# A change to a kernel

A Trainium2 kernel in Tile for eight cores. Each change is traced through the code before it is run; then its result is given, and at the end why.

## The inputs

From the reference program:

~~~python
kernel_name = 'mk_seq_preln_d1_jaxref_r8_008e20'
~~~

The reference program's inputs, by name, type and shape, before any split over the cores:

~~~text
L0_attn_x: bfloat16 [32, 256, 128]
L0_attn_W_in: bfloat16 [512, 128]
L0_attn_conv_w: bfloat16 [256, 1, 4]
L0_attn_conv_b: bfloat16 [256]
L0_attn_W_gate: bfloat16 [96, 256]
L0_attn_W_delta: bfloat16 [256, 64]
L0_attn_delta_bias: bfloat16 [256]
L0_attn_A_log: bfloat16 [256, 16]
L0_attn_D: bfloat16 [256]
L0_attn_W_out: bfloat16 [128, 256]
L0_ffn_gate_w: bfloat16 [8, 128]
L0_ffn_w_gate: bfloat16 [8, 128, 176]
L0_ffn_w_up: bfloat16 [8, 128, 176]
L0_ffn_w_down: bfloat16 [8, 176, 128]
L0_ffn_sw_gate: bfloat16 [128, 352]
L0_ffn_sw_up: bfloat16 [128, 352]
L0_ffn_sw_down: bfloat16 [352, 128]
~~~

## The kernel

This version passes the check below.

~~~python
import numpy as np
import ml_dtypes
import concourse.bass as bass
from concourse import mybir
from concourse.kernels.custom_comms.mesh import tile_mesh_allgather_device
ALU = mybir.AluOpType
AF = mybir.ActivationFunctionType
BF = mybir.dt.bfloat16
F32 = mybir.dt.float32
AX = mybir.AxisListType.X
CORES = ("core_a", "core_b", "hbm")
GROUPS = [list(range(8))]
H2 = 2
NG = 2
S = 16
E = 8
FE = 176
NF = E * FE
NSH = 352
def input_shard_spec():
    return {"L0_attn_x": (CORES, None, None)}
def kernel(tc, ins, outs):
    nc = tc.nc
    out = outs[0][:, :, :]
    V, G, A, PE, SP = nc.vector, nc.gpsimd, nc.scalar, nc.tensor, nc.sync
    I = {k[3:]: v[(slice(None),) * len(v.shape)] for k, v in ins.items()}
    x_d = I["attn_x"]
    cst = np.zeros((128, 192), np.float32)
    cst[:, :128] = np.eye(128)
    cst[:, 128:] = np.tile(np.eye(64), (2, 1))
    cst_d = nc.inline_tensor(cst.astype(ml_dtypes.bfloat16), name="cst")
    with (
        tc.tile_pool(name="w", bufs=1) as wp,
        tc.tile_pool(name="act", bufs=1) as ap,
        tc.tile_pool(name="rot", bufs=2) as rp,
        tc.tile_pool(name="dr", bufs=1, space=bass.MemoryType.DRAM) as dp,
        tc.tile_pool(name="psx", bufs=2, space=bass.MemoryType.PSUM) as px,
        tc.tile_pool(name="psm", bufs=3, space=bass.MemoryType.PSUM) as pm,
        tc.tile_pool(name="psy", bufs=1, space=bass.MemoryType.PSUM) as py,
    ):
        def mm_bank(name, dt=F32, cols=512):
            return pm.tile([128, cols], dt, name=name, tag="mm")
        xt = [wp.tile([128, 4, 128], BF, name=f"x{g}") for g in range(NG)]
        xgd = x_d.rearrange("n (t b) d -> (n t) (b d)", b=4)
        cs = wp.tile([128, 192], BF, name="cs")
        ident = cs[:, :128]
        win = wp.tile([128, 4, 128], BF, name="win")
        cw = wp.tile([128, 2, 4], BF, name="cw")
        wg_ = wp.tile([96, 256], BF, name="wgate")
        wd_ = wp.tile([128, 2, 64], BF, name="wdelta")
        cols = wp.tile([128, 3, 2], BF, name="cols")
        alog = wp.tile([128, 2, S], BF, name="alog")
        wo_ = wp.tile([128, 256], BF, name="wout")
        gw_ = wp.tile([8, 128], BF, name="gw")
        SP.dma_start(out=xt[0][:].rearrange("p b d -> p (b d)"), in_=xgd[:128])
        A.dma_start(out=cs[:], in_=cst_d[:, :])
        SP.dma_start(out=win[:], in_=I["attn_W_in"].rearrange("(a p) d -> p a d", p=128))
        A.dma_start(out=cw[:], in_=I["attn_conv_w"].rearrange("(a p) o k -> p a (o k)", p=128))
        SP.dma_start(out=alog[:], in_=I["attn_A_log"].rearrange("(a p) s -> p a s", p=128))
        SP.dma_start(out=xt[1][:].rearrange("p b d -> p (b d)"), in_=xgd[128:])
        SP.dma_start(out=wg_[:], in_=I["attn_W_gate"])
        SP.dma_start(out=wd_[:], in_=I["attn_W_delta"].rearrange("(a p) r -> p a r", p=128))
        SP.dma_start(out=gw_[:], in_=I["ffn_gate_w"])
        SP.dma_start(out=wo_[:], in_=I["attn_W_out"])
        for i, nm_ in enumerate(("attn_conv_b", "attn_delta_bias", "attn_D")):
            G.dma_start(out=cols[:, i], in_=I[nm_].rearrange("(a p) -> p a", p=128))
        xr = wp.tile([128, 4, 2, 128], BF, name="xr")
        wg = wp.tile([128, 14 * 128], BF, name="wg")
        wu = wp.tile([128, 14 * 128], BF, name="wu")
        wdn = wp.tile([128, 14, 128], BF, name="wdn")
        def load_late():
            SP.dma_start(out=xr[:].rearrange("p n c d -> p n (c d)"), in_=x_d.rearrange("n (t c) d -> t n (c d)", c=2))
            SP.dma_start(out=wu[:, :NF].rearrange("d (e f) -> d e f", e=E),
                         in_=I["ffn_w_up"].rearrange("e d f -> d e f"))
            SP.dma_start(out=wu[:, NF:NF + NSH], in_=I["ffn_sw_up"])
            for j in range(11):
                for e, z in segs[j]:
                    if z is not None:
                        lo = max(128 * j, e * FE)
                        hi = min(128 * j + 128, (e + 1) * FE)
                        SP.dma_start(out=wuz[:, z, lo - 128 * j:hi - 128 * j],
                                     in_=I["ffn_w_up"][e, :, lo - e * FE:hi - e * FE])
            SP.dma_start(out=wg[:, :NF].rearrange("d (e f) -> d e f", e=E),
                         in_=I["ffn_w_gate"].rearrange("e d f -> d e f"))
            SP.dma_start(out=wg[:, NF:NF + NSH], in_=I["ffn_sw_gate"])
            SP.dma_start(out=wdn[:, :11, :], in_=I["ffn_w_down"].rearrange("e f d -> (e f) d")
                         .rearrange("(j p) d -> p j d", p=128))
            SP.dma_start(out=wdn[:, 11:13, :], in_=I["ffn_sw_down"][:256].rearrange("(j p) d -> p j d", p=128))
            SP.dma_start(out=wdn[:96, 13, :], in_=I["ffn_sw_down"][256:])
        xnT = [ap.tile([128, 2, 259], BF, name=f"xnT{g}") for g in range(NG)]
        u = [ap.tile([128, 2, 2, 256], BF, name=f"u{g}") for g in range(NG)]
        so = [ap.tile([128, 2, 2, 256], BF, name=f"so{g}") for g in range(NG)]
        dl = [ap.tile([128, 2, 2, 256], BF, name=f"dl{g}") for g in range(NG)]
        du = [ap.tile([128, 2, 2, 256], BF, name=f"du{g}") for g in range(NG)]
        duT = [ap.tile([128, 4, 2, 128], BF, name=f"duT{g}") for g in range(NG)]
        dgb = [ap.tile([128, 4, S, 64], BF, name=f"dgb{g}") for g in range(NG)]
        cbc = [ap.tile([128, 2, S, 256], BF, name=f"cbc{g}") for g in range(NG)]
        yg = [ap.tile([128, 2, 256], BF, name=f"yg{n}") for n in range(4)]
        NFB = 20
        fb = [ap.tile([128, 2, 2, 256], BF, name=f"fb{i}") for i in range(NFB)]
        bT = [ap.tile([128, 4, S], BF, name=f"bT{g}") for g in range(NG)]
        npow = wp.tile([128, 4], F32, name="npow")
        colf = wp.tile([128, 3, 2], F32, name="colf")
        wint = wp.tile([128, 4, 256], BF, name="wint")
        wot = wp.tile([128, 2, 128], BF, name="wot")
        wbc = wp.tile([128, 2, 32], BF, name="wbc")
        wz = wp.tile([128, 2, 256], BF, name="wz")
        nega = wp.tile([128, 2, S], F32, name="nega")
        ddiag = wp.tile([128, 2, 128], BF, name="ddiag")
        def ln_stats(src, nb):
            st = rp.tile([128, nb, 6], F32, name="st")
            mv = rp.tile([128, nb, 2], F32, name="mv")
            for b in range(nb):
                V.bn_stats(out=st[:, b, :], in_=src[:, b, :])
            for b in range(nb):
                V.bn_aggr(out=mv[:, b, :], in_=st[:, b, :])
            ve = rp.tile([128, nb], F32, name="ve")
            V.tensor_scalar(out=ve[:], in0=mv[:, :, 1], scalar1=1e-5, scalar2=None, op0=ALU.add)
            rs = rp.tile([128, nb], F32, name="rs")
            G.tensor_tensor(out=rs[:], in0=ve[:], in1=npow[:, :nb], op=ALU.pow)
            return mv, rs
        def normalise(dst, src, mv, rs, nb, eng):
            if eng is A:
                nm = rp.tile([128, nb], F32, name="nm")
                V.scalar_tensor_tensor(out=nm[:], in0=mv[:, :, 0], scalar=-1.0, in1=rs[:], op0=ALU.mult, op1=ALU.mult)
            for b in range(nb):
                if eng is A:
                    A.activation(dst[:, b, :], src[:, b, :], AF.Identity, scale=rs[:, b:b + 1], bias=nm[:, b:b + 1])
                else:
                    V.tensor_scalar(out=dst[:, b, :], in0=src[:, b, :], scalar1=mv[:, b, 0:1], scalar2=rs[:, b:b + 1],
                                    op0=ALU.subtract, op1=ALU.mult)
        wout = wp.tile([128, 2, 128], BF, name="woutT")
        gwc = wp.tile([128, 2, 8], BF, name="gwc")
        wog = wp.tile([128, 2, 2, 8], BF, name="wog")
        xrT = wp.tile([128, 4, 2, 128], BF, name="xrT")
        segs = []
        nsplit = 0
        for j in range(11):
            e0 = (128 * j) // FE
            e1 = (128 * j + 127) // FE
            if e0 == e1:
                segs.append([(e0, None)])
            else:
                segs.append([(e0, nsplit), (e1, nsplit + 1)])
                nsplit += 2
        wuz = wp.tile([128, nsplit, 128], BF, name="wuz")
        gh = wp.tile([8, 2, 128], BF, name="gh")
        def prep_router_rows():
            gs = wp.tile([8, 1], F32, name="gs")
            V.tensor_reduce(out=gs[:], in_=gw_[:], axis=AX, op=ALU.add)
            V.tensor_scalar(out=gs[:], in0=gs[:], scalar1=1.0 / 128, scalar2=None, op0=ALU.mult)
            gf = wp.tile([8, 128], F32, name="gf")
            V.tensor_scalar(out=gf[:], in0=gw_[:], scalar1=gs[:], scalar2=None, op0=ALU.subtract)
            V.tensor_copy(out=gh[:, 0, :], in_=gf[:])
            V.tensor_tensor(out=gh[:, 1, :], in0=gf[:], in1=gh[:, 0, :], op=ALU.subtract)
        def prep_router_T():
            pt = bank("pd", "pt1", BF)
            for i in range(2):
                PE.transpose(pt[:, 256 + 8 * i:264 + 8 * i], gh[:, i, :], ident[:8, :8])
            for a in range(2):
                PE.transpose(pt[:, a * 128:(a + 1) * 128], wo_[:, a * 128:(a + 1) * 128], ident)
            return pt
        def prep_router_evac(pt):
            V.tensor_copy(out=gwc[:], in_=pt[:, 256:272].rearrange("p (i e) -> p i e", i=2))
            V.tensor_copy(out=wout[:], in_=pt[:, :256].rearrange("p (a h) -> p a h", a=2))
        def prep_router():
            ptr = prep_router_T()
            yield
            prep_router_evac(ptr)
        def prep_late():
            pw = mm_bank("pw")
            for a in range(2):
                for i in range(2):
                    PE.matmul(pw[:, a * 8:a * 8 + 8], wo_[:, a * 128:(a + 1) * 128], gwc[:, i, :], start=(i == 0), stop=(i == 1))
            yield
            for a in range(2):
                V.tensor_copy(out=wog[:, a, 0, :], in_=pw[:, a * 8:a * 8 + 8])
            for a in range(2):
                V.tensor_tensor(out=wog[:, a, 1, :], in0=pw[:, a * 8:a * 8 + 8], in1=wog[:, a, 0, :], op=ALU.subtract)
            for n in range(4):
                px_ = mm_bank("pxr", BF, 1024)
                for c in range(2):
                    PE.transpose(px_[:, c * 128:(c + 1) * 128], xr[:, n, c, :], ident)
                A.copy(xrT[:, n].rearrange("p c t -> p (c t)"), px_[:, :256])
                yield
        def spread_b(eng, g, s0, s1, bs=range(4)):
            n = s1 - s0
            for b in bs:
                eng.tensor_tensor(out=dgb[g][:, b, s0:s1],
                                  in0=cs[:, 128:].unsqueeze(1).broadcast_to([128, n, 64]),
                                  in1=bT[g][:, b, s0:s1].unsqueeze(2).broadcast_to([128, n, 64]), op=ALU.mult)
        def quarter(t, b):
            return t.rearrange("p q (t b) -> p b (q t)", b=4)[:, b, :]
        zero = wp.tile([128, 512], BF, name="zero")
        def bank(tag, name, dt=F32):
            pool, bufs = {"mm": (pm, 3), "x": (px, 2), "y": (py, 2), "pd": (py, 1)}[tag]
            return pool.tile([128, 512 if dt is F32 else 1024], dt, name=name, tag=tag, bufs=bufs)
        after_start = []
        def input_stage():
            V.memset(zero[:], 0.0)
            V.memset(npow[:], -0.5)
            wps = bank("pd", "warm")
            def warm(n):
                for _ in range(n):
                    PE.matmul(wps[:], zero[:, :128], zero[:], start=True, stop=True)
            warm(9)
            G.memset(xnT[0][:, :, 0:3], 0.0)
            G.memset(xnT[1][:, :, 0:3], 0.0)
            for i in range(8):
                G.memset(fb[i][:, :, :, 0:1], 0.0)
            G.memset(wg[:, NF + NSH:], 0.0)
            G.memset(wu[:, NF + NSH:], 0.0)
            G.memset(wdn[96:, 13, :], 0.0)
            A.activation(nega[:], alog[:], AF.Exp)
            dmy = rp.tile([128, 1], F32, name="dmy")
            A.activation(dmy[:], zero[:, 0:1], AF.Silu)
            cwf = rp.tile([128, 2, 4], F32, name="cwf")
            dg = []
            for a in range(2):
                d_ = rp.tile([128, 2, 256], BF, name="ch", bufs=6)
                dg.append(d_[:].rearrange("p s (x h) -> p (s x) h", x=2))
            def wint_diag(a):
                for k in range(4):
                    V.tensor_scalar(out=dg[a][:, k, :], in0=ident, scalar1=cwf[:, a, k:k + 1], scalar2=None, op0=ALU.mult)
            def wint_mm(a):
                ps = bank("mm", "ps_wint")
                PE.matmul(ps[:], win[:, a, :], dg[a].rearrange("p k h -> p (k h)"), start=True, stop=True)
                return ps[:].rearrange("p (k h) -> p k h", k=4)
            tp = bank("y", "tpx", BF)
            def to_hidden_mm(g, xn):
                for b in range(4):
                    PE.transpose(tp[:, 512 * g + b * 128:512 * g + (b + 1) * 128], xn[:, b, :], ident)
            def to_hidden_evac(g, eng, b0, b1):
                eng(xnT[g][:, :, 3:].rearrange("p q (t b) -> p q b t", b=4)[:, :, b0:b1],
                    tp[:, 512 * g:512 * g + 512].rearrange("p (b q t) -> p q b t", b=4, q=2)[:, :, b0:b1])
            mv0, rs0 = ln_stats(xt[0], 4)
            V.tensor_copy(out=cwf[:], in_=cw[:])
            wint_diag(0)
            G.tensor_copy(out=colf[:], in_=cols[:])
            G.tensor_scalar(out=nega[:], in0=nega[:], scalar1=-1.0, scalar2=0.0, op0=ALU.mult, op1=ALU.add)
            pt2 = bank("y", "pt2", BF)
            for a in range(2):
                PE.transpose(pt2[:, 512 + a * 128:512 + (a + 1) * 128], win[:, 2 + a, :], ident)
            pw0 = wint_mm(0)
            A.copy(wint[:, :, 0:128], pw0)
            for a in range(2):
                PE.transpose(pt2[:64, a * 128:(a + 1) * 128], wd_[:, a, :], ident)
            for a in range(2):
                PE.transpose(pt2[:, 256 + a * 96:256 + a * 96 + 96], wg_[:, a * 128:(a + 1) * 128], ident[:96, :96])
            wdt = wp.tile([64, 256], BF, name="wdt")
            A.copy(wdt[:], pt2[:64, :256])
            xn0 = rp.tile([128, 2, 256], BF, name="hs", bufs=5)[:].rearrange("p s (x h) -> p (s x) h", x=2)
            normalise(xn0, xt[0], mv0, rs0, 4, V)
            to_hidden_mm(0, xn0)
            to_hidden_evac(0, A.copy, 0, 2)
            to_hidden_evac(0, A.copy, 2, 4)
            psd = bank("mm", "psd")
            for a in range(2):
                PE.matmul(psd[:, a * 256:(a + 1) * 256], wg_[:64, a * 128:(a + 1) * 128], wdt[:], start=True, stop=True)
            wint_diag(1)
            pw1 = wint_mm(1)
            A.copy(wint[:, :, 128:256], pw1)
            mv1, rs1 = ln_stats(xt[1], 4)
            G.memset(wuz[:], 0.0)
            for i in range(8, NFB):
                G.memset(fb[i][:, :, :, 0:1], 0.0)
            conv(0, 0, "x")
            conv_act(0, 0)
            V.tensor_copy(out=wot[:], in_=pt2[:, 512:768].rearrange("p (a h) -> p a h", a=2))
            V.tensor_copy(out=wbc[:], in_=pt2[:, 256:448].rearrange("p (a h) -> p a h", a=2)[:, :, 64:96])
            V.tensor_copy(out=wz[:], in_=psd[:].rearrange("p (a h) -> p a h", a=2))
            conv(0, 1, "x")
            conv_act(0, 1)
            xn1 = rp.tile([128, 2, 256], BF, name="hs", bufs=5)[:].rearrange("p s (x h) -> p (s x) h", x=2)
            normalise(xn1, xt[1], mv1, rs1, 4, V)
            delta(0, "x")
            pc = c_mm(0)
            pb = b_mm(0)
            for a in range(2):
                V.tensor_scalar(out=ddiag[:, a, :], in0=ident, scalar1=colf[:, 2, a:a + 1], scalar2=None, op0=ALU.mult)
            prep_router_rows()
            softplus(0)
            delta_u(0, 0)
            transpose_du(0, 0, "pd", evac=False)
            to_hidden_mm(1, xn1)
            b_evac(0, pb)
            spread_b(V, 0, 0, 2)
            transpose_evac(0, 0)
            c_evac(0, pc)
            spread_b(G, 0, 2, 4)
            spread_b(G, 0, 6, 10)
            after_start.append(lambda: to_hidden_evac(1, V.tensor_copy, 0, 4))
            load_late()
        pus = {}
        def conv(g, a, tag, ks=range(4)):
            if (g, a) not in pus:
                pus[g, a] = bank(tag, "pu")
            pu = pus[g, a]
            for k in ks:
                PE.matmul(pu[:], wint[:, k, a * 128:(a + 1) * 128], xnT[g][:, :, k:k + 256],
                          start=(k == 0), stop=(k == 3))
        def conv_act(g, a):
            A.activation(u[g][:, a].rearrange("p q t -> p (q t)"), pus.pop((g, a))[:], AF.Silu, bias=colf[:, 0, a:a + 1])
        pzs = {}
        def delta(g, tag, ms=(0, 1)):
            for m in ms:
                pz = bank(tag, "pz")
                for a in range(2):
                    PE.matmul(pz[:], wz[:, a, m * 128:(m + 1) * 128], u[g][:, a].rearrange("p q t -> p (q t)"),
                              start=(a == 0), stop=(a == 1))
                pzs[g, m] = pz
        def delta_u(g, m):
            V.tensor_tensor(out=du[g][:, m], in0=dl[g][:, m], in1=u[g][:, m], op=ALU.mult)
        def softplus(g, ms=(0, 1)):
            for m in ms:
                A.activation(dl[g][:, m].rearrange("p q t -> p (q t)"), pzs[g, m][:], AF.Softplus, bias=colf[:, 1, m:m + 1])
        def c_mm(g):
            pc = bank("mm", "pc")
            for a in range(2):
                PE.matmul(pc[:S, :], wbc[:, a, 16:32], u[g][:, a].rearrange("p q t -> p (q t)"), start=(a == 0), stop=(a == 1))
            return pc
        def b_mm(g):
            pb = bank("mm", "pb")
            for b in range(4):
                for a in range(2):
                    PE.matmul(pb[:, b * S:(b + 1) * S], quarter(u[g][:, a], b), wbc[:, a, :16],
                              start=(a == 0), stop=(a == 1))
            return pb
        def b_evac(g, pb):
            V.tensor_copy(out=bT[g][:], in_=pb[:, :64].rearrange("p (b s) -> p b s", b=4))
        def c_evac(g, pc):
            csb = rp.tile([S, 2, 256], BF, name="csb")
            (V.tensor_copy if g == 0 else A.copy)(csb[:], pc[:S, :].rearrange("p (q t) -> p q t", q=2))
            cdr = dp.tile([2, S, 256], BF, name=f"cdr{g}")
            SP.dma_start(out=cdr[:, :, :].rearrange("q s t -> s q t"), in_=csb[:])
            for i in range(4):
                for q in range(2):
                    SP.dma_start(out=cbc[g][:, q, 4 * i:4 * i + 4],
                                 in_=cdr[q, 4 * i:4 * i + 4].unsqueeze(0).broadcast_to([128, 4, 256]))
        def outgate(g, tags=("mm", "mm")):
            for a in range(2):
                po = bank(tags[a], "po")
                PE.matmul(po[:], wot[:, a, :], xnT[g][:, :, 3:], start=True, stop=True)
                A.activation(so[g][:, a].rearrange("p q t -> p (q t)"), po[:], AF.Silu)
        tds = {}
        def transpose_du(g, a, tag, evac=True):
            td = bank(tag, "td", BF)
            for b in range(4):
                PE.transpose(td[:, b * 128:(b + 1) * 128], quarter(du[g][:, a], b), ident)
            tds[g, a] = td
            if evac:
                transpose_evac(g, a)
        def transpose_evac(g, a):
            td = tds.pop((g, a))
            V.tensor_copy(out=duT[g][:, :, a, :], in_=td[:, :512].rearrange("p (b h) -> p b h", b=4))
        def first_group():
            spread_b(V, 0, 4, 6)
            yield
            after_start[0]()
            delta_u(0, 1)
            yield
            transpose_du(0, 1, "pd")
            yield
            for s0 in (10, 12, 14):
                spread_b(G, 0, s0, s0 + 2)
                yield
                yield
            yield from prep_router()
        def second_group():
            for a in range(2):
                for i in range(4):
                    conv(1, a, "mm", (i,))
                    yield
            yield
            yield
            conv_act(1, 0)
            conv_act(1, 1)
            outgate(0, ("mm", "pd"))
            yield
            delta(1, "mm", (0,))
            yield
            delta(1, "mm", (1,))
            outgate(1, ("mm", "pd"))
            softplus(1)
            hold[0] = False
            yield
            pb = b_mm(1)
            yield
            b_evac(1, pb)
            yield
            todo = [(V, s0, b0) for s0 in (0, 2) for b0 in (0, 2)] + [(G, s0, b0) for s0 in range(4, 16, 2) for b0 in (0, 2)]
            def piece(i):
                e, s0, b0 = todo[i]
                spread_b(e, 1, s0, s0 + 2, (b0, b0 + 1))
            for i in (4, 5, 6):
                piece(i)
                yield
            pc = c_mm(1)
            piece(7)
            yield
            c_evac(1, pc)
            piece(8)
            yield
            for m in range(2):
                delta_u(1, m)
                piece(9 + 3 * m)
                yield
                transpose_du(1, m, "mm", evac=False)
                piece(2 * m)
                piece(10 + 3 * m)
                yield
                transpose_evac(1, m)
                piece(2 * m + 1)
                piece(11 + 3 * m)
                yield
            piece(15)
        hold = [True]
        fs = {}
        ORDER = [[(a, sp) for blk in range(2) for a in range(2) for sp in range(4 * blk, 4 * blk + 4)],
                 [(a, sp) for a in range(2) for sp in range(8)]]
        def exps(g):
            for i, (a, sp) in enumerate(ORDER[g]):
                f = fb[(16 * g + i) % NFB]
                fs[g, a, sp] = f
                for s in range(2):
                    q = slice(0, 1) if g == 0 and i in SPLIT else slice(0, 2)
                    A.activation(f[:, q, s, 1:], dl[g][:, a, q, 1:], AF.Exp,
                                 scale=nega[:, a, 2 * sp + s:2 * sp + s + 1])
                    yield
                if g == 0 and i == 7:
                    yield from exps_rest(SPLIT[:1])
            done[g] = True
        def exps_rest(units):
            for i, (a, sp) in enumerate(ORDER[0]):
                if i in units:
                    for s in range(2):
                        A.activation(fs[0, a, sp][:, 1, s, 1:], dl[0][:, a, 1, 1:], AF.Exp,
                                     scale=nega[:, a, 2 * sp + s:2 * sp + s + 1])
                        yield
        SPLIT = (0, 11, 12, 13, 14, 15)
        done = [False, False]
        chunks = [(n, a, sp) for n in range(4) for a, sp in ORDER[n // 2]]
        K = len(chunks)
        xbs, chs, yps = {}, {}, {}
        def emit_x(k):
            n, a, sp = chunks[k]
            g, q = divmod(n, 2)
            xb = px.tile([128, 2, 256], F32, name="xb", tag="x")
            for _ in range(0 if k < 12 else 1 if k < 23 else 2 if k < 41 else 0):
                PE.matmul(xb[:].rearrange("p s t -> p (s t)"), ident, zero[:], start=True, stop=True)
            for b in range(4):
                PE.matmul(xb[:].rearrange("p s (t b) -> p s b t", b=4)[:, :, b, :], duT[g][64 * q:64 * q + 64, b, a, :],
                          dgb[g][64 * q:64 * q + 64, b, 2 * sp:2 * sp + 2, :], start=True, stop=True)
            xbs[k] = xb
        def emit_scan(k):
            n, a, sp = chunks[k]
            g, q = divmod(n, 2)
            hs = rp.tile([128, 2, 256], BF, name="hs", bufs=5)
            V.tensor_tensor_scan(out=hs[:].rearrange("p s t -> p (s t)"),
                                 data0=fs[g, a, sp][:, q].rearrange("p s t -> p (s t)"),
                                 data1=xbs.pop(k)[:].rearrange("p s t -> p (s t)"),
                                 initial=0.0, op0=ALU.mult, op1=ALU.add)
            ch = rp.tile([128, 2, 256], BF, name="ch", bufs=6)
            (V if k >= K - 2 or k in (4, 5, 6, 8, 9, 13, 16, 19) or k in (22, 27) else G).tensor_tensor(out=ch[:], in0=hs[:], in1=cbc[g][:, q, 2 * sp:2 * sp + 2], op=ALU.mult)
            chs[k] = ch
        def emit_y(k):
            n, a, sp = chunks[k]
            g, q = divmod(n, 2)
            if sp == 0:
                yps[n, a] = py.tile([128, 256], F32, name="yp", tag="y", bufs=2)
                PE.matmul(yps[n, a][:], ddiag[:, a, :], u[g][:, a, q, :], start=True, stop=False)
            ch = chs.pop(k)
            for s in range(2):
                PE.matmul(yps[n, a][:], ident, ch[:, s, :], start=False, stop=(sp == 7 and s == 1))
        def emit_yg(k):
            n, a, sp = chunks[k]
            if sp == 7:
                g, q = divmod(n, 2)
                V.tensor_tensor(out=yg[n][:, a], in0=yps.pop((n, a))[:], in1=so[g][:, a, q], op=ALU.mult)
        R = {}
        def router(n, mode):
            fast = mode == "fast"
            pace = {"fast": {0: 1, 1: 1, 4: 1, 6: 1}, "late": {1: 1, 4: 1, 6: 1, 13: 1},
                    "slow": {1: 2, 2: 1, 3: 1, 4: 2, 5: 1, 6: 1, 7: 1, 8: 1, 9: 1, 11: 1, 13: 1},
                    "mid": {1: 1, 4: 2, 5: 1, 6: 1, 7: 1, 9: 1, 13: 1}}[mode]
            pp = bank("x" if fast else "mm", "p1")
            p1 = pp[:, :256].rearrange("p (b d) -> p b d", d=128)
            pl = pp[:, 256:272]
            def project(part):
                for i in part:
                    for c in range(2):
                        if i == 0:
                            PE.matmul(p1[:, c, :], ident, xr[:, n, c, :], start=(c == 0), stop=False)
                        else:
                            PE.matmul(p1[:, c, :], ygc(n)[:, i - 1, c, :], wout[:, i - 1, :], start=False, stop=False)
            def logits(part):
                for k in part:
                    for c in range(2):
                        for i in range(2):
                            lhs, rhs = (xrT[:, n, c, :], gwc[:, i, :]) if k == 0 else (ygc(n)[:, k - 1, c, :], wog[:, k - 1, i, :])
                            PE.matmul(pl[:, c * 8:c * 8 + 8], lhs, rhs, start=False, stop=(k == 2 and c == 1 and i == 1))
            project((0, 1))
            logits((0, 1))
            for _ in range(pace.get(0, 0)):
                yield
            project((2,))
            logits((2,))
            lr = pl.rearrange("p (b e) -> p b e", e=8)
            if mode in ("slow", "mid"):
                x1 = rp.tile([128, 2, 128], F32, name="x1", bufs=1)
                ls = rp.tile([128, 2, 8], F32, name="ls")
                A.copy(x1[:], p1)
                A.copy(ls[:], lr)
                p1, lr = x1, ls
            for _ in range(pace.get(1, 0)):
                yield
            st = rp.tile([128, 2, 6], F32, name="st2")
            mv = rp.tile([128, 2, 2], F32, name="mv2")
            for b in range(2):
                V.bn_stats(out=st[:, b, :], in_=p1[:, b, :])
            mx = rp.tile([128, 2, 8], F32, name="mx")
            if not fast:
                for b in range(2):
                    V.max(out=mx[:, b, :], in_=lr[:, b, :])
            for _ in range(pace.get(2, 0)):
                yield
            for b in range(2):
                V.bn_aggr(out=mv[:, b, :], in_=st[:, b, :])
            xn = rp.tile([128, 2, 128], BF, name="xn2")
            mk = rp.tile([128, 2, 8], F32, name="mk")
            if not fast:
                V.tensor_tensor(out=mk[:], in0=lr[:], in1=mx[:, :, 1:2].broadcast_to([128, 2, 8]), op=ALU.is_ge)
            for _ in range(pace.get(3, 0)):
                yield
            ve = rp.tile([128, 2], F32, name="ve2")
            V.tensor_scalar(out=ve[:], in0=mv[:, :, 1], scalar1=1e-5, scalar2=4.0, op0=ALU.add, op1=ALU.mult)
            rh = rp.tile([128, 2], F32, name="rh")
            G.tensor_tensor(out=rh[:], in0=ve[:], in1=npow[:, :2], op=ALU.pow)
            if fast:
                for b in range(2):
                    V.max(out=mx[:, b, :], in_=lr[:, b, :])
                for b in range(2):
                    V.tensor_scalar(out=xn[:, b, :], in0=p1[:, b, :], scalar1=mv[:, b, 0:1], scalar2=None, op0=ALU.subtract)
                V.tensor_tensor(out=mk[:], in0=lr[:], in1=mx[:, :, 1:2].broadcast_to([128, 2, 8]), op=ALU.is_ge)
            for _ in range(pace.get(4, 0)):
                yield
            hb = rp.tile([128, 2], F32, name="hb")
            V.scalar_tensor_tensor(out=hb[:], in0=mx[:, :, 0], scalar=-1.0, in1=rh[:], op0=ALU.mult, op1=ALU.mult)
            th = rp.tile([128, 2, 8], F32, name="th")
            for b in range(2):
                A.activation(th[:, b, :], lr[:, b, :], AF.Tanh, scale=rh[:, b:b + 1], bias=hb[:, b:b + 1])
            if fast:
                dgr = rp.tile([128, 2, 128], BF, name="dgr", bufs=1)
                for b in range(2):
                    V.tensor_scalar(out=dgr[:, b, :], in0=ident, scalar1=rh[:, b:b + 1], scalar2=2.0, op0=ALU.mult, op1=ALU.mult)
            else:
                r2 = rp.tile([128, 2], F32, name="r2")
                V.tensor_scalar(out=r2[:], in0=rh[:], scalar1=2.0, scalar2=None, op0=ALU.mult)
            for _ in range(pace.get(5, 0)):
                yield
            if not fast:
                nm = rp.tile([128, 2], F32, name="nm2")
                V.scalar_tensor_tensor(out=nm[:], in0=mv[:, :, 0], scalar=-1.0, in1=r2[:], op0=ALU.mult, op1=ALU.mult)
                for b in range(2):
                    A.activation(xn[:, b, :], p1[:, b, :], AF.Identity, scale=r2[:, b:b + 1], bias=nm[:, b:b + 1])
            for _ in range(pace.get(6, 0)):
                yield
            xT = rp.tile([128, 256], BF, name="xT")
            om = rp.tile([128, 2, 8], F32, name="om")
            if fast:
                tp = mm_bank("tp2")
                for b in range(2):
                    PE.matmul(tp[:, b * 128:(b + 1) * 128], xn[:, b, :], dgr[:, b, :], start=True, stop=True)
            else:
                tp = mm_bank("tp2", BF, 1024)
                for b in range(2):
                    PE.transpose(tp[:, b * 128:(b + 1) * 128], xn[:, b, :], ident)
                A.copy(xT[:], tp[:, :256])
            if fast:
                A.copy(xT[:], tp[:, :256])
            V.tensor_scalar(out=om[:], in0=th[:], scalar1=-1.0, scalar2=1.0, op0=ALU.mult, op1=ALU.add)
            for _ in range(pace.get(7, 0)):
                yield
            V.reciprocal(out=om[:], in_=om[:])
            for _ in range(pace.get(8, 0)):
                yield
            ee = rp.tile([128, 2, 2, 8], F32, name="ee")
            V.scalar_tensor_tensor(out=ee[:, 1], in0=om[:], scalar=-0.5, in1=mk[:], op0=ALU.add, op1=ALU.mult)
            V.tensor_scalar(out=ee[:, 0], in0=om[:], scalar1=-0.5, scalar2=None, op0=ALU.add)
            for _ in range(pace.get(9, 0)):
                yield
            zz = rp.tile([128, 2, 2], F32, name="zz")
            V.tensor_reduce(out=zz[:], in_=ee[:], axis=AX, op=ALU.add)
            for _ in range(pace.get(10, 0)):
                yield
            den = rp.tile([128, 2], F32, name="den")
            V.scalar_tensor_tensor(out=den[:], in0=zz[:, 0, :], scalar=1e-20, in1=zz[:, 1, :], op0=ALU.mult, op1=ALU.add)
            for _ in range(pace.get(11, 0)):
                yield
            V.reciprocal(out=den[:], in_=den[:])
            for _ in range(pace.get(12, 0)):
                yield
            cm = rp.tile([128, 2, 8], BF, name="cm")
            V.scalar_tensor_tensor(out=cm[:], in0=ee[:, 1], scalar=2.5, in1=den[:].unsqueeze(2).broadcast_to([128, 2, 8]),
                                   op0=ALU.mult, op1=ALU.mult)
            R[n] = (xT[:], cm)
            for _ in range(pace.get(13, 0)):
                yield
            if mode in ("slow", "mid"):
                tcm = mm_bank("tcm", BF, 1024)
                for b in range(2):
                    PE.transpose(tcm[:8, b * 128:(b + 1) * 128], cm[:, b, :], ident)
                cmT = rp.tile([8, 256], BF, name="cmT")
                A.copy(cmT[:], tcm[:8, :256])
                cmd = dp.tile([8, 256], BF, name=f"cmd{n}")
                SP.dma_start(out=cmd[:], in_=cmT[:])
                R["cmd", n] = cmd
                yield
        def warm(k, tag="y"):
            wps = bank(tag, "warm")
            for _ in range(k):
                PE.matmul(wps[:], zero[:, :128], zero[:], start=True, stop=True)
        def ygc(n):
            return yg[n][:].rearrange("p a (t c) -> p a c t", c=2)
        def experts(n, mode):
            xT, cm = R[n]
            sgs, ups = {}, {}
            xc = rp.tile([128, 8, 256], BF, name="xc", bufs=2)
            hT = rp.tile([128, 14, 256], BF, name="hT")
            pds = []
            def start_down():
                pds.append(bank("pd", "pd")[:, :256].rearrange("p (c d) -> p c d", c=2))
                dst = pds[0]
                for c in range(2):
                    PE.matmul(dst[:, c, :], ident, xr[:, n, c, :], start=(c == 0), stop=False)
                for i in range(2):
                    for c in range(2):
                        PE.matmul(dst[:, c, :], ygc(n)[:, i, c, :], wout[:, i, :], start=False, stop=False)
            def gate(jp):
                pg = mm_bank("pg")
                for i in range(2):
                    j = 2 * jp + i
                    PE.matmul(pg[:, i * 256:(i + 1) * 256], wg[:, j * 128:(j + 1) * 128], xT, start=True, stop=True)
                sg = rp.tile([128, 512], BF, name="sg", bufs=7)
                A.activation(sg[:], pg[:], AF.Silu)
                sgs[jp] = sg
            def up(jp, evac=True, tag="mm"):
                pu = bank(tag, "pup")
                for i in range(2):
                    j = 2 * jp + i
                    o = pu[:, i * 256:(i + 1) * 256]
                    if j >= 11:
                        PE.matmul(o, wu[:, j * 128:(j + 1) * 128], xT, start=True, stop=True)
                    else:
                        for z_, (e, z) in enumerate(segs[j]):
                            w = wu[:, j * 128:(j + 1) * 128] if z is None else wuz[:, z, :]
                            PE.matmul(o, w, xc[:, e, :], start=(z_ == 0), stop=(z_ == len(segs[j]) - 1))
                if evac:
                    us = rp.tile([128, 512], BF, name="us", bufs=4)
                    A.copy(us[:], pu[:])
                    pu = us
                ups[jp] = pu
            def glu(jp, eng=V):
                eng.tensor_tensor(out=hT[:, 2 * jp:2 * jp + 2, :].rearrange("p j t -> p (j t)"), in0=sgs.pop(jp)[:],
                                  in1=ups.pop(jp)[:], op=ALU.mult)
            def down(*jps):
                for jp in jps:
                    for c in range(2):
                        for j in (2 * jp, 2 * jp + 1):
                            PE.matmul(pds[0][:, c, :], hT[:, j, c * 128:(c + 1) * 128], wdn[:, j, :], start=False,
                                      stop=(j == 11 and c == 1))
            def weights(e, tag="mm"):
                pcb = bank(tag, "pcb")
                for i in range(2):
                    for c in range(2):
                        PE.matmul(pcb[:, (2 * i + c) * 128:(2 * i + c + 1) * 128],
                                  cm[:, c, e + i:e + i + 1].broadcast_to([128, 128]), ident, start=True, stop=True)
                return pcb[:].rearrange("p (e t) -> p e t", e=2)
            def weigh(eng, e0, e1, w):
                eng.tensor_tensor(out=xc[:, e0:e1], in0=xT.unsqueeze(1).broadcast_to([128, e1 - e0, 256]), in1=w, op=ALU.mult)
            if mode == "tail":
                cw = rp.tile([128, 8, 256], BF, name="cmb", bufs=1)
                start_down()
                gate(6)
                gate(0)
                up(6, False, "x")
                gate(1)
                gate(2)
                w0 = weights(0, "y")
                w2 = weights(2, "y")
                glu(6)
                weigh(V, 0, 2, w0)
                A.copy(cw[:, 4:6], weights(4, "x"))
                weigh(V, 2, 4, w2)
                gate(3)
                up(0, False, "x")
                glu(0)
                weigh(G, 4, 5, cw[:, 4:5])
                weigh(G, 5, 6, cw[:, 5:6])
                A.copy(cw[:, 6:8], weights(6, "y"))
                up(1, False, "y")
                glu(1)
                weigh(V, 6, 8, cw[:, 6:8])
                gate(4)
                up(2, False, "x")
                glu(2)
                gate(5)
                down(6)
                up(3, False, "y")
                glu(3)
                up(4, False, "x")
                glu(4)
                up(5, True, "y")
                glu(5)
                down(0, 1)
                down(2, 3, 4, 5)
            else:
                cmb = rp.tile([128, 8, 256], BF, name="cmb", bufs=1)
                def spread_w(e):
                    A.copy(cmb[:, e:e + 2], weights(e))
                def wv(e0, e1):
                    weigh(V, e0, e1, cmb[:, e0:e1])
                def wg1(e):
                    weigh(G, e, e + 1, cmb[:, e:e + 1])
                if mode == "mid":
                    for e0, e1 in ((0, 3), (3, 8)):
                        SP.dma_start(out=cmb[:, e0:e1], in_=R["cmd", n][e0:e1, :].unsqueeze(0).broadcast_to([128, e1 - e0, 256]))
                    steps = [
                        (gate, 6, gate, 0),
                        (up, 6, gate, 1),
                        (gate, 2),
                        (glu, 6, wv, (0, 3), wg1, 3, wg1, 4, gate, 3),
                        (up, 0, wg1, 5, gate, 4),
                        (up, 1, wg1, 6, gate, 5),
                        (up, 2, glu, 0, wg1, 7),
                        (up, 3, glu, 1),
                        (up, 4, glu, 2),
                        (up, 5, glu, 3),
                        (start_down, (), glu, 4),
                        (down, (6, 0), glu, 5),
                        (down, (1, 2, 3)),
                        (down, (4, 5)),
                    ]
                else:
                    steps = [
                        (spread_w, 0, spread_w, 2, gate, 6),
                        (spread_w, 4, spread_w, 6, wv, (0, 2), gate, 0),
                        (up, 6, wv, (2, 4), wg1, 4, wg1, 5, gate, 1),
                        (up, 0, gate, 2, gate, 3, wg1, 6, wg1, 7),
                        (up, 1, up, 2, glu, 6, glu, 0),
                        (up, 3, gate, 4, gate, 5),
                        (up, 4, glu, 1, glu, 2),
                        (up, 5, glu, 3),
                        (glu, 4, glu, 5, start_down, (), down, (6, 0)),
                        (down, (1, 2, 3, 4, 5)),
                    ]
                for i, st_ in enumerate(steps):
                    if i == len(steps) - 3 and mode == "mid":
                        every = rp.tile([128, 8, 256], BF, name="every", bufs=1)
                        block = tc.collective(replica_groups=GROUPS, shared_outs=[every[:]], sems=1)
                        cc = block.__enter__()
                    for fn, arg in zip(st_[::2], st_[1::2]):
                        fn(*(arg if isinstance(arg, tuple) else (arg,)))
                    if i + 1 < len(steps):
                        yield
            res = rp.tile([128, 2, 128], BF, name="res")
            A.copy(res[:], pds[0])
            flat = res[:].rearrange("p c d -> p (c d)")
            if mode == "mid":
                (recv,) = cc.sems
                inc = cc.remote_dma_broadcast_einops(every[:], flat, remote_sem=recv, repeat="R p f -> S p R f")
                cc.wait_inc(recv, inc, acquire=[every[:]])
                block.__exit__(None, None, None)
            else:
                every = rp.tile([128, 8, 256], BF, name="every", bufs=1)
                tile_mesh_allgather_device(tc, every[:], flat, "R p f -> S p R f", replica_groups=GROUPS)
            SP.dma_start(out=out.rearrange("(r n) (t c) d -> n t r (c d)", n=4, c=2)[n], in_=every[:])
        def middle(n):
            yield from router(n, ("slow", "mid")[n])
            while not done[1]:
                yield
            yield from experts(n, "mid")
        def third():
            yield from router(2, "late")
            yield from experts(2, "late")
        def run(gen):
            for _ in gen:
                pass
        ET = mybir.EngineType
        with tc.manual_schedule(engines={ET.DVE, ET.Activation, ET.PE, ET.Pool}):
            input_stage()
            ex0 = exps(0)
            def later():
                yield from exps_rest(SPLIT[1:])
                yield from exps(1)
            ex1 = later()
            def step(gen, n):
                for _ in range(n):
                    next(gen, None)
            step(ex0, 6)
            emit_x(0)
            BURST = 3
            side = []
            starts = {0: [first_group()], BURST: [second_group()], 20: [prep_late()], 25: [middle(0)], 36: [middle(1)], 51: [third()]}
            yn = gn = ylast = 0
            for k in range(K):
                if k + 1 < K:
                    emit_x(k + 1)
                for _ in range(2):
                    if next(ex0, True) is True and not hold[0]:
                        next(ex1, None)
                emit_scan(k)
                if k < 4:
                    warm(4 if k < 3 else 2, "mm")
                if k < K - 1:
                    while yn <= k - (4 if 12 <= k < 46 else 2 if k == K - 2 else 3):
                        emit_y(yn)
                        yn += 1
                for j in range(gn, ylast):
                    emit_yg(j)
                gn = max(gn, ylast)
                ylast = yn
                if k == K - 1:
                    emit_y(yn)
                    yn += 1
                    last = router(3, "fast")
                    next(last)
                    for j in range(yn, K):
                        emit_y(j)
                side += starts.get(k, [])
                for gen in list(side):
                    try:
                        next(gen)
                    except StopIteration:
                        side.remove(gen)
            for j in range(gn, K):
                emit_yg(j)
            next(last)
            next(last)
            for gen in side:
                run(gen)
            run(last)
            run(experts(3, "tail"))
~~~

## The check

Each version is built for the chip and then run in the instruction-level simulator with its race detector on. The run must end, and the outputs must be finite and agree with the reference within bounds. A version can fail by a data race, a semaphore race, a deadlock, NaN or inf, wrong values, a read of memory that it has not written, or a refusal by the build. The simulator fills memory that was never written with NaN and refuses most reads of bytes that still belong to an earlier tile. Tile gives a tile its slot at its first write; tiles of one tag take their slots in the order in which the code first writes them, while other ready work may be reordered; a deadlock over slots is found when the kernel is built. The race detector takes semaphore waits and drains, with what follows from them, as order. Queue order serves between TensorE's matmuls and transposes, except in the row-tile case below; on another engine it does not order a compute instruction's write after an earlier compute instruction's read, whatever the distance. It also counts as data races, when nothing orders them, two engines on one PSUM bank and 32-partition quadrant, reads included; two matmuls from different row tiles of one tiling mode into one bank and quadrant; and two Pool instructions in which different Q7 cores both read or both write the same 16 partitions, the cores being counted from each operand's start partition. A wait on an engine's compute instruction covers its earlier compute instructions. Most reads of SBUF or PSUM bytes last written under another tensor's name are refused, padding included.

## Change 1, to the kernel above

~~~diff
--- before.py
+++ after.py
@@ -34,8 +34,8 @@
         tc.tile_pool(name="act", bufs=1) as ap,
         tc.tile_pool(name="rot", bufs=2) as rp,
         tc.tile_pool(name="dr", bufs=1, space=bass.MemoryType.DRAM) as dp,
-        tc.tile_pool(name="psx", bufs=2, space=bass.MemoryType.PSUM) as px,
-        tc.tile_pool(name="psm", bufs=3, space=bass.MemoryType.PSUM) as pm,
+        tc.tile_pool(name="psx", bufs=3, space=bass.MemoryType.PSUM) as px,
+        tc.tile_pool(name="psm", bufs=2, space=bass.MemoryType.PSUM) as pm,
         tc.tile_pool(name="psy", bufs=1, space=bass.MemoryType.PSUM) as py,
     ):
         def mm_bank(name, dt=F32, cols=512):
@@ -193,7 +193,7 @@
             return t.rearrange("p q (t b) -> p b (q t)", b=4)[:, b, :]
         zero = wp.tile([128, 512], BF, name="zero")
         def bank(tag, name, dt=F32):
-            pool, bufs = {"mm": (pm, 3), "x": (px, 2), "y": (py, 2), "pd": (py, 1)}[tag]
+            pool, bufs = {"mm": (pm, 2), "x": (px, 3), "y": (py, 2), "pd": (py, 1)}[tag]
             return pool.tile([128, 512 if dt is F32 else 1024], dt, name=name, tag=tag, bufs=bufs)
         after_start = []
         def input_stage():
@@ -380,7 +380,7 @@
             delta(1, "mm", (0,))
             yield
             delta(1, "mm", (1,))
-            outgate(1, ("mm", "pd"))
+            outgate(1, ("pd", "pd"))
             softplus(1)
             hold[0] = False
             yield
@@ -636,8 +636,8 @@
                 for i in range(2):
                     for c in range(2):
                         PE.matmul(dst[:, c, :], ygc(n)[:, i, c, :], wout[:, i, :], start=False, stop=False)
-            def gate(jp):
-                pg = mm_bank("pg")
+            def gate(jp, tag="mm"):
+                pg = bank(tag, "pg")
                 for i in range(2):
                     j = 2 * jp + i
                     PE.matmul(pg[:, i * 256:(i + 1) * 256], wg[:, j * 128:(j + 1) * 128], xT, start=True, stop=True)
@@ -684,7 +684,7 @@
                 gate(6)
                 gate(0)
                 up(6, False, "x")
-                gate(1)
+                gate(1, "x")
                 gate(2)
                 w0 = weights(0, "y")
                 w2 = weights(2, "y")
@@ -804,8 +804,10 @@
             starts = {0: [first_group()], BURST: [second_group()], 20: [prep_late()], 25: [middle(0)], 36: [middle(1)], 51: [third()]}
             yn = gn = ylast = 0
             for k in range(K):
-                if k + 1 < K:
+                if k <= 12:
                     emit_x(k + 1)
+                if 12 <= k < K - 2:
+                    emit_x(k + 2)
                 for _ in range(2):
                     if next(ex0, True) is True and not hold[0]:
                         next(ex1, None)
~~~

### Trace

1. Hunks in order.
   - Pools: `psx` goes from 2 to 3 bufs and `psm` from 3 to 2.
   - `bank`: the table is changed to match, tag "x" 3 and tag "mm" 2.
   - `second_group`: `outgate(1, ("pd", "pd"))` replaces ("mm", "pd").
   - `gate`: takes a tag, default "mm"; its tile now comes through `bank`.
   - Tail: `gate(1, "x")`.
   - Main loop: `emit_x(k + 1)` for k <= 12, and `emit_x(k + 2)` for 12 <= k < K - 2.

2. PSUM space. x 3 + mm 2 + y 2 + pd 1 = 8 tiles of 2 KiB per partition, exactly the 8 banks. `emit_x` calls `px.tile` and `mm_bank` calls `pm.tile` with pool defaults 3 and 2, the same numbers that `bank` passes. `bank(tag, "pg")` is [128, 512] F32, the same shape as before. Space closes.

3. Is every x chunk emitted exactly once? K = 64. `emit_x(0)` comes before the loop. k = 0..12 give 1..13. k = 12 also gives 14, k = 13 gives 15, and k = 61 gives 63; k = 62 and 63 give none. All of 0..63 appear once and in order, so `xbs.pop(k)` always finds its entry.

4. Do three x slots hold the deeper prefetch? At k = 12, before `emit_scan(12)`, chunks 12, 13 and 14 are open. Tile 14 needs the slot of 11, whose only reader, the scan of 11, was emitted at k = 11. At k = 40, chunk 42 takes the slot of 39, read by scan 39 at k = 39. At k = 61, chunk 63 takes that of 60. Each wait points to earlier-written code. The product in `emit_scan(k - 1)` needs a `ch` slot (bufs 6), that is `emit_y(k - 7)`. With a lag of 4, iteration k-2 has already emitted y up to k-6. No cycle here.

5. Does the earlier `emit_x` read `dgb` or `duT` before the code writes them? Chunk 32 is the first of group 1 and now goes out at k = 30, not 31. `second_group` starts at k = 3:
   - k = 3..10: eight convs; k = 11 and 12: bare yields.
   - k = 13: `conv_act` and `outgate(0)`.
   - k = 14 and 15: the two deltas, with `outgate(1)` and `softplus(1)` at 15.
   - k = 16: `b_mm`; k = 17: `b_evac`; k = 18..20: pieces 4, 5, 6.
   - k = 21: `c_mm` and piece 7; k = 22: `c_evac` and piece 8.
   - k = 23..25: m = 0, pieces 9, 0, 10, 1, 11, with `transpose_evac(1, 0)` at 25.
   - k = 26..28: m = 1, pieces 12, 2, 13, 3, 14, with the second evacuation at 28.
   - k = 29: `piece(15)`.

   All 16 pieces cover s = 0..15 and both halves of b. The last write is emitted at k = 29, one trip before chunk 32 reads. Closed, with a margin of one trip.

6. Group 0 under the new lead. Chunk 14 (a = 1, sp = 6) reads s = 12 and 13, and chunk 15 reads s = 14 and 15. `first_group` writes s0 = 10, 12, 14 at k = 3, 5, 7. `duT[0]` for a = 1 is written at k = 2. Chunks 14 and 15 go out at k = 12 and 13. Closed.

7. Two mm slots in `input_stage`. Order of first writes: pw0, psd, pw1, pc, pb. pw1 takes pw0's slot after `A.copy(wint[:, :, 0:128], pw0)`. psd is read by the `wz` copy and pw1 by its A.copy, both before `c_mm(0)`. pc and pb then fill both slots; `b_evac` and `c_evac` come before the first `warm(4..., "mm")` at k = 0. Tag "x" in this stage: two conv tiles, each followed by `conv_act`, then two pz tiles read by `softplus(0)`. Three slots suffice.

8. mm during k = 3..24. `warm(2, "mm")` at k = 3 precedes the first conv and has only PE writes. The pu tiles of (1, 0) and (1, 1) then hold both slots until `conv_act` at k = 13. Does another mm tile start in between? `warm` stops after k = 3, and `first_group` uses "pd" only. None does. At k = 13 the mm po follows both `conv_act` lines. At k = 14 and 15, pz0 and pz1 fill both slots, with `softplus(1)` after `outgate(1)`. An mm tile in `outgate(1)` would wait for a slot that only the later softplus frees; the diff moves it to "pd".

9. The pd pair. Earlier pd tiles in the main loop are `td` at k = 2, `pt1` at k = 9 with its evacuation at k = 10, and `po` of `outgate(0)` at k = 13. At k = 15 the first po waits for the k = 13 Silu. The second po is written after the first one's Silu line, so PE waits once for ScalarE, which waits only on the first matmul. `start_down` takes pd much later. No cycle.

10. The `prep_late` overlap. k = 20: pw takes a slot. k = 21: `c_mm` takes the other, since pb was evacuated at 17. `prep_late` then emits the `wog` reads of pw before the first `px_`. k = 22: `c_evac` precedes the next `px_`. k = 24: td (evacuation postponed) and the last `px_`, which has its own A.copy. k = 25: `transpose_evac` precedes `pp` of `middle(0)`. At most two are open. The td of k = 27 stays open to 28, and no mm tile of the router is left open across a yield then, because the "slow" `pp` is copied to x1 and ls at once.

11. Later mm use. `gate`, `up` and `spread_w` outside the tail, and tp2 and tcm, each emit their A evacuation directly after the matmuls, so one free slot is enough. The exception is router(2, "late"): `pp` stays open from k = 51 to the `xn` activation at k = 53, and its tp2 is written after that. The two middles work through the other slot meanwhile. No second long-lived mm tile exists then.

12. The tail. Router 3's `pp` is an x tile; every scan of an xb is emitted before it, and its last readers come before the tail. In the tail, `up(6, False, "x")` holds one x slot until `glu(6)`. `gate(1, "x")` takes another and frees it by its Silu. `weights(4, "x")` comes after `glu(6)`. `up(0)`, `up(2)` and `up(4)` on x each have their glu before the next x tile. The y sequence keeps its order.

13. Bank conflicts and row tiles. `emit_x` uses rows 0–63 or 64–127 according to q, while its warm matmuls use all rows. The Trainium skill's PSUM page says that row tiles writing one bank at once collide. Do two chunks of different q meet in one bank? A slot is refilled only after the scan that read all of the earlier tile's matmuls, so a VectorE read stands between them. `pg` in an x bank is full-row and begins with `start=True`. By the same page, start clears bits for its bank and quadrants only, so open groups in other banks are untouched. Both 256-column halves of pg use `start=True`, and neither accumulates.

14. Weighing. No fault was found. The riskiest access is `emit_x(32)` at k = 30 reading `dgb[1]`; `piece(15)` at k = 29 closes it. Next is the two-slot mm pressure at k = 15, closed by `outgate(1, ("pd", "pd"))`. The forecast is a pass.

Verdict before the run: it passes the check (chance of passing: 90 in 100).

### Result

The version passed the check.

## Why change 1 passed

A near version deadlocked:

~~~text
concourse.bass_interp.DeadlockException: Deadlock detected!
Tile po_716 (needed by I-717, InstMatmult from kernel.py::343) is waiting for a slot of tag 'mm' of pool 'psm' (bufs=2); all of that tag's slots are held by pz_698, pz_713.
If the tiles on a line above must be live at the same time, raise bufs= for their tag or give some of them another tag.
Core 0, ins I-718, InstActivation from kernel.py::344 deadlocked waiting for instruction I-717, InstMatmult from kernel.py::343 to complete in instruction I-718
Core 0, ins I-720, InstMatmult from kernel.py::343 deadlocked waiting for instruction I-717, InstMatmult from kernel.py::343 to start in instruction I-720
[cut]
~~~

From that version to this one:

~~~diff
--- before.py
+++ after.py
@@ -381,5 +381,5 @@
             yield
             delta(1, "mm", (1,))
-            outgate(1, ("mm", "pd"))
+            outgate(1, ("pd", "pd"))
             softplus(1)
             hold[0] = False
@@ -637,6 +637,6 @@
                     for c in range(2):
                         PE.matmul(dst[:, c, :], ygc(n)[:, i, c, :], wout[:, i, :], start=False, stop=False)
-            def gate(jp):
-                pg = mm_bank("pg")
+            def gate(jp, tag="mm"):
+                pg = bank(tag, "pg")
                 for i in range(2):
                     j = 2 * jp + i
@@ -685,5 +685,5 @@
                 gate(0)
                 up(6, False, "x")
-                gate(1)
+                gate(1, "x")
                 gate(2)
                 w0 = weights(0, "y")
@@ -800,5 +800,4 @@
             step(ex0, 6)
             emit_x(0)
-            emit_x(1)
             BURST = 3
             side = []
@@ -806,5 +805,7 @@
             yn = gn = ylast = 0
             for k in range(K):
-                if k and k + 2 < K:
+                if k <= 12:
+                    emit_x(k + 1)
+                if 12 <= k < K - 2:
                     emit_x(k + 2)
                 for _ in range(2):
@@ -812,6 +813,4 @@
                         next(ex1, None)
                 emit_scan(k)
-                if k == 0:
-                    emit_x(2)
                 if k < 4:
                     warm(4 if k < 3 else 2, "mm")
~~~

The tightest place is `second_group` at k = 14 and 15, now that tag "mm" has two slots. `delta(1, "mm", (0,))` and `delta(1, "mm", (1,))` fill both with pz tiles. Their only reader is `softplus(1)`, written after `outgate(1, ...)`.

In the near version `outgate(1, ("mm", "pd"))` asked for a third mm tile. The message says it directly: `po_716` waits for a slot of 'mm' (bufs=2), all held by `pz_698` and `pz_713`. The Silu I-718 waits for that matmul, I-717. The softplus that would free a slot is written behind that Silu on ScalarE, so under the manual schedule the wait closes on itself.

Here `outgate(1, ("pd", "pd"))` takes the one "pd" slot twice. The second `po` waits only for the Silu that reads the first, and that Silu needs only its own matmul. The softplus is then reached and frees both mm slots. In the kernel before the change, three mm slots held pz, pz and po together.

The deciding rule comes from the message and the code: a tile waits for a slot until the readers of an earlier holder are done, and those readers must not be queued behind it. The near version's other differing lines, `gate(1, "x")` and the `emit_x` timing, have no separate run.

On a chip. No chip run of this version is shown, and a pass in the simulator leaves that open.

The trace in hindsight. The forecast was right. Steps 8 and 9 decided it: both mm slots full of pz tiles, softplus written after `outgate(1)`, and "pd" reused through its own Silu. The near run confirms step 8's counterfactual.

Step 7 holds: its mm list is the code's, and the four x tiles fit three slots because each `conv_act` precedes `delta(0, "x")`.

Steps 5 and 14 pair the wrong write with chunk 32. That chunk has a = 0 and sp = 0 and reads s = 0 and 1, which pieces 0 and 1 write at k = 24 and 25; `piece(15)` writes s = 14 and 15, first read by chunk 39 at k = 37. The margin before chunk 32 is five trips, not one, and the forecast does not change.

Step 11 is wrong that both middles use the other mm slot while `pp` is open. At k = 51 and 52 `middle(0)` has only its last `down` steps left, which use "pd", and it ends at k = 52; only `middle(1)` takes mm tiles then.

To carry over. When a pool tag loses a slot under a manual schedule, list at each point which tiles of that tag are open, and check that no new tile's first write stands ahead of the only instruction that frees them.
